# A change to a kernel

A Trainium2 kernel in raw Bass. Each change is traced through the code before it is run; then its result is given, and at the end why.

## The inputs

From the reference program:

~~~python
kernel_name = 'mk_conv_seq_d2_conv_nchw256_8c8d96'
~~~

The reference program's inputs, by name, type and shape:

~~~text
x: float32 [4, 256, 64, 64]
L0_conv_w1: float32 [128, 256, 7, 7]
L0_conv_b1: float32 [128]
L0_conv_w2: float32 [49, 128, 1, 1]
L0_conv_b2: float32 [49]
L1_conv_w1: float32 [64, 256, 1, 1]
L1_conv_g1: float32 [64]
L1_conv_b1: float32 [64]
L1_conv_w2: float32 [64, 64, 3, 3]
L1_conv_g2: float32 [64]
L1_conv_b2: float32 [64]
L1_conv_w3: float32 [256, 64, 1, 1]
L1_conv_g3: float32 [256]
L1_conv_b3: float32 [256]
~~~

## The kernel

This version passes the check below. Parts that the changes do not touch are left out, as marked.

~~~python
from contextlib import ExitStack
import numpy as np
import concourse.bass as bass
from concourse import mybir
F32 = mybir.dt.float32
F32R = mybir.dt.float32r
ALU = mybir.AluOpType
ACT = mybir.ActivationFunctionType
AX_X = mybir.AxisListType.X
P = 128
B, C, H, W = 4, 256, 64, 64
CB = C // P
# ... lines 13 to 17 left out
SPX = SH * SW
HALF = SPX // 2
# ... lines 20 to 22 left out
MID1 = 64
STEPS = 4 * B
# ... lines 25 to 59 left out
DRAIN = STEPS - LAG
# ... lines 61 to 79 left out
def build(nc, x, w1, b1, w2, b2, v1, g1, c1, v2, g2, c2, v3, g3, c3, out):
    bands = nc.dram_tensor("bands", (BANDS,), F32, kind="Internal").ap()
    x1_dram = nc.dram_tensor("x1_dram", (STEPS, CB, P, SPX), F32, kind="Internal").ap()
    y1_dram = nc.dram_tensor("y1_dram", (STEPS, MID1, SPX), F32, kind="Internal").ap()
    top = ExitStack()
    with top:
        def sem(name):
            return top.enter_context(nc.semaphore(name))
        def sb(stack, name, shape, dt=F32):
            return stack.enter_context(nc.sbuf_tensor(name, shape, dt))
# ... lines 90 to 95 left out
        stats1 = sb(top, "stats1", [MID1, 2 * STEPS, 6])
# ... lines 97 to 120 left out
        v1raw = sb(l0a, "v1raw", [MID1, C])
# ... lines 122 to 133 left out
        x1 = sb(l0b, "x1", [P, CB, HALF])
        x1_hi = sb(l0b, "x1_hi", [P, CB, HALF], F32R)
        x1_lo = sb(l0b, "x1_lo", [P, CB, HALF], F32R)
        y1 = sb(l0b, "y1", [MID1, 2, HALF])
        logit = sb(l0b, "logit", [P, 4, BANK])
        me = sb(l0b, "me", [P, BANK])
        mo = sb(l0b, "mo", [P, BANK])
        probs = sb(l0b, "probs", [P, 4, 4, KK])
        raw = sb(l0b, "raw", [P, NT, PXB])
        l0b.close()
        l0r.close()
        l0.close()
        l1 = ExitStack()
        y = sb(l1, "y", [P, 8, SPX])
        v2_hi = sb(l1, "v2_hi", [P, 6, P], F32R)
        v2_lo = sb(l1, "v2_lo", [P, 6, P], F32R)
        v3_hi = sb(l1, "v3_hi", [P, 2, C], F32R)
        v3_lo = sb(l1, "v3_lo", [P, 2, C], F32R)
        v3raw = sb(l1, "v3raw", [P, CB, 2, MID1])
        v2raw = sb(l1, "v2raw", [MID1, 2, MID1 * 9])
        stats = sb(l1, "stats", [P, 16, 6])
        mv = sb(l1, "mv", [P, 16])
        scale = sb(l1, "scale", [P, 4])
        shift = sb(l1, "shift", [P, 4])
        l0d = ExitStack()
        xq2 = sb(l0d, "xq2", [P, 4, CB, 8, W])
        xT2_hi = sb(l0d, "xT2_hi", [P, NT, C], F32R)
        xT2_lo = sb(l0d, "xT2_lo", [P, NT, C], F32R)
        band2_hi = sb(l0d, "band2_hi", [P, NT, WIN, SW], F32R)
        band2_lo = sb(l0d, "band2_lo", [P, NT, WIN, SW], F32R)
# ... lines 164 to 169 stand in the diff
        h2_lo = sb(h2s, "h2_lo", [P, 8, SPX], F32R)
        stats3 = sb(h2s, "stats3", [P, CB, 32, 6])
        h2s.close()
        h1_hi = sb(l1, "h1_hi", [P, B, 2, SH + 1, SW + 2], F32R)
        h1_lo = sb(l1, "h1_lo", [P, B, 2, SH + 1, SW + 2], F32R)
        x1in = sb(l1, "x1in", [P, X1_SLOTS, 4, SPX])
        l1.close()
        outs = [y[:, 4 * k:4 * k + 4, :].rearrange("p i e -> p (i e)").rearrange("p (r c) -> p r c", c=W) for k in range(2)]
        zeroed, consts, masked = sem("zeroed"), sem("consts"), sem("masked")
        small_loaded, bn_loaded, w1_loaded = sem("small_loaded"), sem("bn_loaded"), [sem("w1_loaded0"), sem("w1_loaded1")]
        bands_zero, edge_done = sem("bands_zero"), sem("edge_done")
        prep_pe, prep_dve = sem("prep_pe"), sem("prep_dve")
        weff_done, whi_done, wf_done, wlo_done = sem("weff_done"), sem("whi_done"), sem("wf_done"), sem("wlo_done")
        v1_hi_done, v1_lo_done = sem("v1_hi_done"), sem("v1_lo_done")
        wmade, wsum_hi_done, wsum_lo_done = sem("wmade"), sem("wsum_hi_done"), sem("wsum_lo_done")
        x_loaded = [sem(f"x_loaded{i}") for i in range(XBUFS)]
        pads_done, a_done, b_done, c_done = sem("pads_done"), sem("a_done"), sem("b_done"), sem("c_done")
        sig_dve, sig_pool, sig_step = sem("sig_dve"), sem("sig_pool"), sem("sig_step")
        sig_hi_done, sig_lo_done, chunk_done = sem("sig_hi_done"), sem("sig_lo_done"), sem("chunk_done")
        comb_done, spilled, add_done = sem("comb_done"), sem("spilled"), sem("add_done")
        max_done, sub_done, exp_done = sem("max_done"), sem("sub_done"), sem("exp_done")
        norm_done, probs_done = sem("norm_done"), sem("probs_done")
        scattered, raw_loaded = sem("scattered"), [sem("raw_loaded0"), sem("raw_loaded1")]
        bt_done, band_hi_done, band_lo_done = sem("bt_done"), sem("band_hi_done"), sem("band_lo_done")
        xq_loaded = [sem("xq_loaded0"), sem("xq_loaded1")]
        xq2_loaded = [sem(f"xq2_loaded{i}") for i in range(4)]
        xt_done, xT_hi_done, xT_lo_done = sem("xt_done"), sem("xT_hi_done"), sem("xT_lo_done")
# ... lines 197 to 203 stand in the diff
        relu1, h1_hi_done, h1_lo_done = sem("relu1"), sem("h1_hi_done"), sem("h1_lo_done")
        relu2, h2_hi_done, h2_lo_done, h2_lo_pool = sem("relu2"), sem("h2_hi_done"), sem("h2_lo_done"), sem("h2_lo_pool")
        c2_done, c2_copied, c2_stat = sem("c2_done"), sem("c2_copied"), sem("c2_stat")
        c3_done, c3_stat = sem("c3_done"), sem("c3_stat")
        f_done, f_added, f_out = sem("f_done"), sem("f_added"), sem("f_out")
        x1_back = [sem(f"x1_back{k}") for k in range(X1_SLOTS)]
        out_stored = [sem("out_stored0"), sem("out_stored1")]
        block = top.enter_context(nc.Block())
        def schedule(q):
            conv = q // 2 if q < 2 * PAIRS else None
            first = SLOTS * q
            image = q - LAG if 0 <= q - LAG < STEPS else None
            tail = q - LAG - 1 if 0 <= q - LAG - 1 < STEPS else None
            coming = q - LAG + 1 if 0 <= q - LAG + 1 < STEPS else None
            soft = q // 2 - 1 if q % 2 == 0 and 0 <= q // 2 - 1 < PAIRS else None
            return conv, first, image, tail, coming, soft
        def positions(flat, off, step):
            return bass.AP(tensor=flat.tensor, offset=flat.offset + off,
                           ap=[list(flat.ap[0]), [step, 4 * JN], [4 * JN * step, 8], [1, 2]])
        def packed(flat):
            return flat.rearrange("p (m g b) -> p m g b", g=8, b=2)
        def every_fourth(flat, t):
            return flat[:, 2 * t:2 * t + 8 * SH * JN - 6].rearrange("p (m b) -> p m b", b=2)[:, ::4, :]
        def xflat(i):
            return xbuf[:, i % XBUFS, :]
        def made(eng, k):
            eng.wait_ge(sig_pool if chunk_of(k)[1] in BY_POOL else sig_dve, signals(k))
        def split(k, i):
# ... lines 232 to 245 left out
        def wait_slot(eng, g, t):
# ... lines 247 to 250 left out
                    eng.wait_ge(chunk_done, NCHUNK)
            elif t >= 4:
                eng.wait_ge(unit_done, len(UNITS) * g + last_unit(t - 4) + 1)
            elif g:
                eng.wait_ge(unit_done, len(UNITS) * (g - 1) + last_unit(t + 4) + 1)
        def band_at(g, t):
            if g >= DRAIN:
                return band2_hi[:, t, :, :], band2_lo[:, t, :, :]
            return band_hi[:, t % 4, :, :], band_lo[:, t % 4, :, :]
        def xT_pair(g, pt):
            if g >= DRAIN:
                return xT2_hi[:, 2 * pt:2 * pt + 2, :], xT2_lo[:, 2 * pt:2 * pt + 2, :]
            at = (NT * g + 2 * pt) % XT_SLOTS
            return xT_hi[:, at:at + 2, :], xT_lo[:, at:at + 2, :]
        def wait_xT(eng, g, pt):
            if g >= DRAIN:
                if g > DRAIN:
                    eng.wait_ge(unit_done, len(UNITS) * (g - 1) + last_unit(2 * pt + 1) + 1)
                else:
                    eng.wait_ge(chunk_done, NCHUNK)
                return
            before = NT * g + 2 * pt + 1 - XT_SLOTS
            if before >= 0:
                eng.wait_ge(unit_done, len(UNITS) * (before // NT) + last_unit(before % NT) + 1)
        def late(g, h):
            return 2 * g + h >= 2 * DRAIN - 1
        def second(g, h):
            return g >= DRAIN and h == 1
        def psX(g, h):
# ... lines 280 to 285 stand in the diff
            return None if second(g, h) else 2 * g + h
        turns = []
        def take(kind, g, i):
            late = [t for t in turns if t[4]]
            now = (kind, g, i) == ("proj", DRAIN - 1, 1) or g >= DRAIN
            turns.append((kind, g, i, (2, 5, 6, 7)[len(late) % 4] if now else 5 + len(turns) % 3, now))
        for q in range(2 * PAIRS):
            conv, first, image, tail, coming, soft = schedule(q)
            for kind, of, i in (("band", image, 0), ("x", image, 0), ("band", image, 1), ("band", image, 2),
                                ("proj", tail, 1), ("x", image, 1), ("band", image, 3), ("band", image, 4),
                                ("x", image, 2), ("band", image, 5), ("band", image, 6), ("x", image, 3),
                                ("band", image, 7), ("proj", image, 0)):
                if of is not None:
                    take(kind, of, i)
        for g in range(DRAIN, STEPS):
            if g == DRAIN + 1:
                take("proj", g - 1, 1)
            for t in range(NT):
                if t % 2 == 0:
                    take("x", g, t // 2)
                if t == 2 and g != DRAIN + 1:
                    take("proj", g - 1, 1)
                take("band", g, t)
            take("proj", g, 0)
        take("proj", STEPS - 1, 1)
        turn_of = {t[0:3]: n for n, t in enumerate(turns)}
        def turn_bank(kind, g, i):
            return ps[:, turns[turn_of[kind, g, i]][3], :]
        def take_bank(eng, kind, g, i):
            n = turn_of[kind, g, i]
            held = [t for t in turns[0:n] if t[3] == turns[n][3]]
            if held:
# ... lines 318 to 320 left out
                elif before == "x":
                    eng.wait_ge(xT_lo_done, 4 * gb + ib + 1)
                else:
                    eng.wait_ge(y1_done, 2 * gb + ib + 1)
# ... lines 325 to 327 left out
            return turn_bank(kind, g, i)
# ... lines 329 to 338 left out
        def v2_of(rows, ty):
            at = (ty % 2) * 3 * MID1
            return psR[ty // 2][rows, at:at + 3 * MID1].rearrange("p (t m) -> p t m", m=MID1)
        def v2_blocks(v):
            even, odd = slice(0, MID1), slice(MID1, P)
# ... lines 344 to 346 left out
        def _(sp):
# ... lines 348 to 383 left out
            def load_xq(g, pt):
                if g == DRAIN + 1:
                    sp.wait_ge(chunk_done, NCHUNK)
                elif g > DRAIN + 1:
                    sp.wait_ge(xt_done, 4 * (g - 1) + pt + 1)
                elif pt >= 2:
                    sp.wait_ge(xt_done, 4 * g + pt - 1)
                elif g:
# ... lines 392 to 400 left out
                        sp.dma_start(xq[:, pt % 2, cb, :, :], src).then_inc(xq_loaded[pt % 2], 16)
            def spill(s, first):
                sp.wait_ge(comb_done, comb(s, C_ZERO - 1 if first == 1 else C_INF))
                if s:
                    sp.wait_ge(add_done, 2 * s)
                cols = slice(1, 3) if first == 1 else slice(0, 4, 3)
                sp.dma_start(up[0:P - 2, cols, :], logit[2:P, cols, 0:3 * KP]).then_inc(spilled, 16)
                sp.dma_start(dn[2:P, cols, :], logit[0:P - 2, cols, BANK - 3 * KP:BANK]).then_inc(spilled, 16)
            def scatter(s):
                sp.wait_ge(probs_done, s + 1)
                for h in range(2):
                    if s:
                        sp.wait_ge(raw_loaded[h], 16 * 2 * s)
                n = (K - 1) * SW + K
                for row in range(4):
                    dst = bass.AP(tensor=bands.tensor, offset=32 * row * PXSTRIDE + (row + 1) * SW - PAD,
                                  ap=[[TSTRIDE, P], [8 * PXSTRIDE + 1, 4], [1, n]])
                    sp.dma_start(dst, wide[:, :, row, 0:n]).then_inc(scattered, 16)
            def load_raw(g, h):
                sp.wait_ge(scattered, 64 * (g // 2 + 1))
                if g:
                    sp.wait_ge(bt_done, NT * (g - 1) + (5 if h == 0 else NT))
                else:
                    sp.wait_ge(chunk_done, 1)
                src = bass.AP(tensor=bands.tensor, offset=(8 * h + g % 2) * TSTRIDE,
                              ap=[[PXSTRIDE, P], [2 * TSTRIDE, 4], [1, PXB]])
                sp.dma_start(raw[:, 4 * h:4 * h + 4, :], src).then_inc(raw_loaded[h], 16)
            def store_y(g):
# ... lines 429 to 440 stand in the diff
                if soft is not None:
                    spill(soft, 0)
                if image is not None:
                    load_xq(image, 2)
                if q % 2 == 1 and conv is not None:
                    load_x(2 * conv + XBUFS)
                if tail is not None:
                    store_y(tail)
                if image is not None:
                    load_xq(image, 3)
                if soft is not None:
                    scatter(soft)
                if q % 2 == 1 and conv is not None:
                    load_x(2 * conv + 1 + XBUFS)
                    spill(conv, 1)
                if coming is not None:
                    load_xq(coming, 0)
                    load_raw(coming, 0)
                if coming is not None:
                    load_xq(coming, 1)
                    load_raw(coming, 1)
            def load_v():
                sp.wait_ge(chunk_done, NCHUNK)
                sp.wait_ge(comb_done, COMBOS * PAIRS)
                for g in range(2):
                    sp.dma_start(v3raw[:, :, g, :], v3.rearrange("(b p) m x y -> p b (m x y)", p=P)).then_inc(v_loaded, 16)
                    sp.dma_start(v2raw[:, g, :], v2.rearrange("o i y x -> o (i y x)")).then_inc(v_loaded, 16)
            for q in range(2 * PAIRS):
                half(q)
            spill(PAIRS - 1, 0)
            load_v()
            for pt in (2, 3):
                load_xq(DRAIN, pt)
            for pt in range(4):
                load_xq(DRAIN + 1, pt)
            store_y(DRAIN - 1)
            scatter(PAIRS - 1)
            for h in range(2):
                load_raw(DRAIN + 1, h)
            store_y(DRAIN)
            for h in range(2):
                for pt in (2 * h, 2 * h + 1):
                    load_xq(DRAIN + 2, pt)
                load_raw(DRAIN + 2, h)
            for i in range(4):
                load_y(i)
            store_y(DRAIN + 1)
            for i in range(4, STEPS - LAG):
                load_y(i)
            store_y(DRAIN + 2)
            for h in range(2):
                sp.wait_ge(x1_stored[h], 16 * STEPS)
            def load_x1(u):
                n, cb = u // 2, u % 2
# ... lines 495 to 501 stand in the diff
                store_out(sp, u)
                if u + X1_SLOTS < 8:
                    load_x1(u + X1_SLOTS)
            for k in range(2):
                sp.wait_ge(out_stored[k], 16 * 8)
        @block.gpsimd
        def _(pool):
            for t in (ident[:, :], gavg[:, :], up[:, :, :], dn[:, :, :], smx[:, :, :]):
                pool.memset(t, 0.0).then_inc(consts, 1)
            for t in (ones[:, :], inside[:, :, :]):
                pool.memset(t, 1.0).then_inc(consts, 1)
            pool.memset(bias[:, :], 0.0).then_inc(consts, 1)
            for c0, c1 in ((0, 2 * PAD), (2 * PAD + W, XC)):
                pool.memset(xbuf[:, :, 0:SH * XC].rearrange("p i (r c) -> p i r c", c=XC)[:, :, :, c0:c1], 0.0).then_inc(consts, 1)
            pool.memset(xbuf[:, :, SH * XC:XLEN], 0.0).then_inc(consts, 1)
            pool.wait_ge(consts, 11)
            puts = [(ident[:, :], 1.0, 0), (gavg[:, :], 0.5, 0), (gavg[:, :], 0.5, 64), (gavg[:, :], 0.5, -64)]
            for i, (t, value, off) in enumerate(puts):
                if i:
                    pool.wait_ge(masked, i)
                pool.affine_select(out=t, in_=t, compare_op=ALU.not_equal, fill=value, base=off, pattern=[[-1, P]],
                                   channel_multiplier=1).then_inc(masked, 1)
            pool.wait_ge(masked, len(puts))
            pool.memset(wide[:, :, :, :], 0.0).then_inc(zeroed, 1)
            def signal(k):
                s, point, cb = chunk_of(k)
                if point not in BY_POOL:
                    return
# ... lines 530 to 533 left out
                pool.tensor_tensor(whole[:, k % TBUFS, :].rearrange("p (m b) -> p m b", b=2), two[:, :, 1, :], two[:, :, 0, :],
                                   ALU.add if point == ONE else ALU.subtract).then_inc(sig_pool, 1)
# ... lines 536 to 562 left out
                if 0 < k < NCHUNK - RING + 2:
                    sig_lo(k + RING - 2)
                if 0 < k < NCHUNK - RING + 1:
                    signal(k + RING - 1)
                for i in range(2 * PAIRS):
                    if i and k == chunk_at(i // 2, TWO, i % 2) - RING + 4:
                        c_of(i)
                    if k == chunk_at(i // 2, INF, i % 2) - RING + 2:
                        pads(i)
            signal(1)
            sig_lo(0)
            signal(2)
            sig_lo(1)
            sig_lo(2)
            for i in range(5):
                filter_lo(i)
            c_of(0)
            for i in range(5, CB * len(WHOLES)):
                if i == 15:
                    sig_lo(3)
                    signal(4)
                filter_lo(i)
            for k in range(NCHUNK):
                slot(k)
            pool.wait_ge(chunk_done, NCHUNK)
            pool.wait_ge(sig_lo_done, NCHUNK)
            for t in (v2_hi, v2_lo, v3_hi, v3_lo):
                pool.memset(t[:, :, :].bitcast(F32), 0.0).then_inc(corners, 1)
# ... lines 591 to 596 stand in the diff
                for t in (h1_hi, h1_lo):
                    pool.memset(t[64 * a:64 * a + 64, :, :, e, 1:SW + 1].bitcast(F32), 0.0).then_inc(borders, 1)
            pool.wait_ge(borders, 4)
            for t in (h1_hi, h1_lo):
                for e in (0, SW + 1):
                    pool.memset(t[:, :, :, :, e:e + 1].bitcast(F32), 0.0).then_inc(borders, 1)
            for i in range(H2_DVE, 8):
                pool.wait_ge(h2_hi_done, i + 1)
                pool.tensor_tensor(h2_lo[:, i, :], y[:, i, :], h2_hi[:, i, :].bitcast(F32), ALU.subtract
                                   ).then_inc(h2_lo_pool, 1)
        @block.scalar
        def _(act):
            def copy(dst, src):
                return act.activation(dst, src, ACT.Copy)
            act.wait_ge(prep_pe, 3)
            for kb in range(CB):
                copy(v1pack[:, kb, 0:MID1], psXT[:, kb * MID1:(kb + 1) * MID1]).then_inc(v1_hi_done, 1)
            act.wait_ge(consts, 11)
            def sig_hi(k):
                made(act, k)
                if k >= RING:
                    act.wait_ge(chunk_done, k - RING + 1)
                copy(split(k, 0), positions(whole[:, k % TBUFS, :], 0, 2)).then_inc(sig_hi_done, 1)
            def whole_hi(i):
                cb, j = divmod(i, len(WHOLES))
                act.wait_ge(wmade, MADE[6] * cb + WHOLE_AT[j])
                copy(w_hi[:, cb, WHOLES[j], :], wsum[:, i % 3, :]).then_inc(wsum_hi_done, 1)
            for i in range(CB * K):
                cb, v = divmod(i, K)
                act.wait_ge(weff_done, i + 1)
                if v in DIRECT:
                    copy(w_hi[:, cb, DIRECT[v], :], psW[i % 4][:, 0:NF]).then_inc(whi_done, 1)
                if cb:
                    act.wait_ge(wmade, MADE[3] if v <= 3 else MADE[6])
                copy(wf[:, v, :], psW[i % 4][:, 0:NF]).then_inc(wf_done, 1)
# ... lines 632 to 643 left out
            def x_hi(g, h):
                act.wait_ge(unit_done, len(UNITS) * g + (5 if h == 0 else 10))
                if before_half(g, h):
                    act.wait_ge(y_done, before_half(g, h))
                for cb in range(CB):
                    copy(x1_of(g, h)[1][:, cb, :], psX(g, h)[cb]).then_inc(x1_hi_done, 1)
            def x_out(g, h):
                if g > DRAIN:
                    act.wait_ge(x1_stored[h], 16 * g)
                elif h == 1 and g < DRAIN:
                    act.wait_ge(x1_stored[0], 16 * (g + 1))
                elif h == 0 and g:
                    act.wait_ge(x1_stored[1], 16 * g)
                for cb in range(CB):
                    if late(g, h):
                        act.wait_ge(x1_lo_done, 4 * g + 2 * h + cb + 1)
                    copy(x1_of(g, h)[0][:, cb, :], psX(g, h)[cb]).then_inc(x1_done, 1)
                act.wait_ge(x1_done, 4 * g + 2 * h + 2)
                act.dma_start(x1_dram[g][:, :, h * HALF:(h + 1) * HALF].rearrange("b p e -> p b e"),
                              x1_of(g, h)[0][:, :, :]).then_inc(x1_stored[h], 16)
            def xT(g, pt):
                act.wait_ge(xt_done, 4 * g + pt + 1)
                wait_xT(act, g, pt)
                copy(xT_pair(g, pt)[0], turn_bank("x", g, pt).rearrange("p (t c) -> p t c", c=C)).then_inc(xT_hi_done, 1)
            def bandhi(g, t):
                act.wait_ge(bt_done, NT * g + t + 1)
                wait_slot(act, g, t)
                lo, hi = band_cols(t)
# ... lines 672 to 680 stand in the diff
                act.activation(probs[:, :, :, 1:KK], probs[:, :, :, 1:KK], ACT.Exp).then_inc(exp_done, 1)
            def half(q):
                conv, first, image, tail, coming, soft = schedule(q)
                for part in range(2 * SLOTS):
                    if part == 0 and tail is not None:
                        x_hi(tail, 1)
                        x_out(tail, 1)
                    if image is not None:
                        if part in (0, 2, 4):
                            bandhi(image, part // 2)
                        if part in (1, 5, 8):
                            xT(image, part // 3)
                        if part == 6:
                            bandhi(image, 3)
                        if part == 7:
                            bandhi(image, 4)
                        if part == 9:
                            bandhi(image, 5)
                        if part == 10:
                            bandhi(image, 6)
                        if part == 11:
                            x_hi(image, 0)
                            x_out(image, 0)
                    if part == 6 and tail is not None:
                        yhalf(tail, 1)
                    if part == 6 and soft is not None:
                        exponentials(soft)
                    if part == 12 and image is not None:
# ... lines 709 to 728 left out
                        exponentials(PAIRS - 1)
                    if t == 7:
                        x_hi(g, 0)
                    bandhi(g, t)
                x_out(g, 0)
                yhalf(g, 0)
            def prepare():
                act.wait_ge(corners, 4)
                act.wait_ge(vt_done, 2)
                for a in range(2):
                    rows = slice(64 * a, 64 * a + 64)
                    for dst, ty in v2_blocks(v2_hi)[3 * a:3 * a + 3]:
                        copy(dst, v2_of(rows, ty)).then_inc(v_hi_done, 1)
                    copy(v3_hi[rows, a, :], psR[1][rows, C:2 * C]).then_inc(v_hi_done, 1)
            for q in range(2 * PAIRS):
                half(q)
            for g in range(DRAIN, STEPS):
                drain(g)
            x_hi(STEPS - 1, 1)
            yhalf(STEPS - 1, 1)
            x_out(STEPS - 1, 1)
            def root(i, k):
                act.wait_ge(bn_dve, k)
                act.activation(mv[:, 8:10], mv[:, 6:8], ACT.Sqrt).then_inc(bn_act, 1)
            root(1, BN1_ROOT)
            act.wait_ge(bn_dve, BN1_END)
            act.wait_ge(y_loaded, 16 * (STEPS - LAG))
            act.wait_ge(unit_done, len(UNITS) * STEPS)
# ... lines 757 to 763 stand in the diff
                    copy(h1_part(h1_hi, i, a), y_part(i, a)).then_inc(h1_hi_done, 1)
            act.wait_ge(h1_lo_done, 16)
            for k in range(16):
                act.wait_ge(c2_done, k + 1)
                copy(y[:, k // 2, (k % 2) * HALF:(k % 2 + 1) * HALF], ps[:, k % 8, :]).then_inc(c2_copied, 1)
            root(2, BN2_ROOT)
            act.wait_ge(bn_dve, BN2_END)
            for i in range(8):
                if i == 0:
                    act.wait_ge(c2_copied, 16)
                act.activation(y[:, i, :], y[:, i, :], ACT.Relu, bias=shift[:, 1:2], scale=scale[:, 1:2]).then_inc(relu2, 1)
                act.wait_ge(relu2, i + 1)
                copy(h2_hi[:, i, :], y[:, i, :]).then_inc(h2_hi_done, 1)
            root(3, BN3_ROOT)
            act.wait_ge(bn_dve, BN3_END)
            for u in range(8):
                cb = u % 2
                for k in range(8):
                    h, a, b = k // 4, (k // 2) % 2, k % 2
                    act.wait_ge(f_added, 8 * u + k + 1)
                    if u >= 2 and k % 4 == 0:
                        act.wait_ge(out_stored[u % 2], 16 * (2 * (u // 2 - 1) + 2))
                    act.activation(outs[u % 2][:, 32 * h + a:32 * h + 32:2, b::2],
                                   x1in[:, u % X1_SLOTS, 2 * a + b, h * HALF:(h + 1) * HALF].rearrange("p (r c) -> p r c", c=SW),
                                   ACT.Relu, bias=shift[:, 2 + cb:3 + cb]).then_inc(f_out, 1)
        @block.tensor
        def _(pe):
            def mm3(dst, l_hi, l_lo, r_hi_, r_lo_, first, last, **kw):
# ... lines 792 to 797 left out
            for kb in range(CB):
                pe.transpose(psXT[:, kb * MID1:(kb + 1) * MID1], v1raw[:, kb * P:(kb + 1) * P],
                             ident[0:MID1, 0:MID1]).then_inc(prep_pe, 1)
# ... lines 801 to 865 left out
            def unit(g, i):
# ... lines 867 to 871 left out
                elif first and g:
# ... lines 873 to 886 left out
            def proj(g, h):
                bank = take_bank(pe, "proj", g, h)
# ... lines 889 to 895 left out
            def half(q):
                conv, first, image, tail, coming, soft = schedule(q)
                for part in range(2 * SLOTS + 1):
# ... lines 899 to 903 left out
                    if part == 5 and tail is not None:
                        proj(tail, 1)
                    if image is not None:
# ... lines 907 to 928 left out
                        if part == 14:
                            unit(image, 6)
                            proj(image, 0)
# ... lines 932 to 935 left out
            def drain(g):
                if g == DRAIN + 1:
                    proj(g - 1, 1)
                    prepare()
                for t in range(NT):
                    if t % 2 == 0:
                        x_T(g, t // 2)
                    if t == 2 and g != DRAIN + 1:
                        proj(g - 1, 1)
# ... lines 945 to 948 left out
                proj(g, 0)
                for i in (7, 8, 9):
                    unit(g, i)
            def prepare():
# ... lines 953 to 955 left out
                for k in range(2):
                    for t in range(6 - 3 * k):
                        mm = pe.transpose(psR[k][:, t * MID1:(t + 1) * MID1], v2raw[:, :, 6 * k + t::9],
                                          ident[0:MID1, 0:MID1])
# ... lines 960 to 965 left out
            for g in range(DRAIN, STEPS):
                drain(g)
            proj(STEPS - 1, 1)
# ... lines 969 to 972 left out
            pe.matmul(ps[:, 7, 0:2], gavg[0:MID1, :], mv[0:MID1, 0:2], start=True, stop=True).then_inc(bn_pe, 1)
# ... lines 974 to 993 left out
            def last(k, cb, a, sub, h):
                return mm3(ps[:, k % 8, :], v3_hi[:, a, cb * P:(cb + 1) * P], v3_lo[:, a, cb * P:(cb + 1) * P],
                           h2_hi[:, sub, h * HALF:(h + 1) * HALF], h2_lo[:, sub, h * HALF:(h + 1) * HALF], True, True)
            for k in range(64):
# ... lines 998 to 1000 left out
                elif k % 8 == 0:
# ... lines 1002 to 1014 left out
        def _(dve):
# ... lines 1016 to 1019 left out
            for i, cols in enumerate((ident[:, 14::16], ident[:, 0::16], ident[:, 0:16], ident[:, P - 16:P],
                                      ident[:, 15::16], ident[:, 1::16])):
                dve.tensor_reduce(edge[:, i:i + 1], cols, AX_X, ALU.add).then_inc(edge_done, 1)
            dve.wait_ge(edge_done, 6)
            dve.tensor_tensor(edge[:, 0:2], edge[:, 0:2], edge[:, 4:6], ALU.add).then_inc(edge_done, 1)
            dve.wait_ge(edge_done, 7)
            dve.tensor_scalar(edge[:, 0:4], edge[:, 0:4], -1.0, 1.0, ALU.mult, ALU.add).then_inc(edge_done, 1)
# ... lines 1027 to 1041 left out
            for kb in range(CB):
                minus(v1pack[:, kb, MID1:P], psXT[:, kb * MID1:(kb + 1) * MID1],
                      v1pack[:, kb, 0:MID1].bitcast(F32)).then_inc(v1_lo_done, 1)
# ... lines 1045 to 1048 left out
            def filter_op(out, factor, a, b):
                if counted[0]:
                    dve.wait_ge(wmade, counted[0])
                dve.scalar_tensor_tensor(out=out, in0=a, scalar=factor, in1=b, op0=ALU.mult, op1=ALU.add).then_inc(wmade, 1)
# ... lines 1053 to 1063 left out
            def signal(k):
# ... lines 1065 to 1072 left out
                def make(factor, a, b, done):
                    dve.scalar_tensor_tensor(out=dst, in0=a, scalar=factor, in1=b, op0=ALU.mult, op1=ALU.add).then_inc(done, 1)
# ... lines 1075 to 1085 left out
            def a_of(i):
# ... lines 1087 to 1090 left out
                dve.scalar_tensor_tensor(out=flat[:, 0:n], in0=flat[:, 0:n], scalar=-2.0, in1=flat[:, 2:n + 2],
                                         op0=ALU.mult, op1=ALU.add).then_inc(a_done, 1)
            def b_of(i):
# ... lines 1094 to 1097 left out
                dve.scalar_tensor_tensor(out=pairs2.rearrange("p (m c) -> p m c", c=4), in0=a, scalar=-0.25, in1=b,
                                         op0=ALU.mult, op1=ALU.add).then_inc(b_done, 1)
# ... lines 1100 to 1121 left out
            def combine(s, i):
# ... lines 1123 to 1134 left out
                elif i < C_HALF:
# ... lines 1136 to 1142 left out
                dve.scalar_tensor_tensor(out=dst, in0=m, scalar=factor, in1=src, op0=ALU.mult, op1=ALU.add).then_inc(comb_done, 1)
            def softmax_top(s):
                dve.wait_ge(spilled, 64 * (s + 1))
                dve.wait_ge(comb_done, COMBOS * (s + 1))
                for i, (t, r0) in enumerate(((up, 4), (dn, 3))):
# ... lines 1148 to 1150 left out
                    dve.scalar_tensor_tensor(out=part, in0=t[:, :, :], scalar=edge[:, i:i + 1], in1=part,
                                             op0=ALU.mult, op1=ALU.add).then_inc(add_done, 1)
# ... lines 1153 to 1161 left out
            def softmax_end(s):
                dve.wait_ge(exp_done, 2 * s + 2)
                m = smx[:, 0:2, :].rearrange("p i (w r) -> p i w r", r=4)
                dve.tensor_reduce(m[:, 0], probs[:, :, :, :], AX_X, ALU.add).then_inc(norm_done, 1)
                dve.wait_ge(norm_done, 3 * s + 1)
                dve.reciprocal(smx[:, 1, :], smx[:, 0, :]).then_inc(norm_done, 1)
                dve.wait_ge(norm_done, 3 * s + 2)
                part = me[:, 0:16 * K].rearrange("p (w r v) -> p w r v", r=4, v=K)
                dve.tensor_tensor(part, m[:, 1].unsqueeze(3).to_broadcast([P, 4, 4, K]),
                                  inside[:, :, :].unsqueeze(2).to_broadcast([P, 4, 4, K]), ALU.mult).then_inc(norm_done, 1)
                dve.wait_ge(norm_done, 3 * s + 3)
                if s:
                    dve.wait_ge(scattered, 64 * s)
                dve.tensor_tensor(wide.rearrange("p w r (u c) -> p (w r) u c", c=SW)[:, :, :, 0:K],
                                  probs.rearrange("p w r (u v) -> p (w r) u v", v=K),
                                  me[:, 0:16 * K].rearrange("p (m v) -> p m v", v=K).unsqueeze(2).to_broadcast([P, 16, K, K]),
                                  ALU.mult).then_inc(probs_done, 1)
            def x_lo(g, h):
                for cb in range(CB):
                    dve.wait_ge(x1_hi_done if late(g, h) else x1_done, 4 * g + 2 * h + cb + 1)
                    if cb == 0 and before_half(g, h):
                        dve.wait_ge(y_done, before_half(g, h))
                    minus(x1_of(g, h)[2][:, cb, :], psX(g, h)[cb], x1_of(g, h)[1][:, cb, :].bitcast(F32)).then_inc(x1_lo_done, 1)
            def xT(g, pt):
                dve.wait_ge(xT_hi_done, 4 * g + pt + 1)
                wait_xT(dve, g, pt)
                hi, lo = xT_pair(g, pt)
                minus(lo, turn_bank("x", g, pt).rearrange("p (t c) -> p t c", c=C), hi.bitcast(F32)).then_inc(xT_lo_done, 1)
            def bandlo(g, t):
                dve.wait_ge(band_hi_done, NT * g + t + 1)
                wait_slot(dve, g, t)
                lo, hi = band_cols(t)
                at = band_at(g, t)
                minus(by_fours(at[1][:, band_rows(t), :]), window_of(turn_bank("band", g, t)[:, lo:hi]),
# ... lines 1196 to 1204 stand in the diff
                          {0: (C_TWO, C_TWO + 1), 2: (C_TWO + 2, C_TWO + 3), 4: (C_HALF, C_HALF + 1, C_HALF + 2), 6: (C_HALF + 3,),
                           8: (C_MHALF, C_MHALF + 1), 10: (C_MHALF + 2, C_MHALF + 3), 12: (C_ZERO,)})
                for part in range(2 * SLOTS):
                    if part == 0 and soft is not None:
                        combine(soft, C_INF)
                    if part in (0, 7) and tail is not None:
                        y_out(tail, part // 7)
                    if image is not None:
                        if part in (1, 3, 5):
                            bandlo(image, part // 2)
                        if part in (2, 6, 9):
                            xT(image, (2, 6, 9).index(part))
                        if part in (7, 8):
                            bandlo(image, part - 4)
                        if part in (10, 11):
                            bandlo(image, part - 5)
                    if part == 2 and tail is not None:
                        x_lo(tail, 1)
                    if part == 12 and image is not None:
                        x_lo(image, 0)
                        xT(image, 3)
                    if conv is not None:
                        for i in combos.get(part, ()):
                            combine(conv, i)
                    if part == 4 and soft is not None:
                        softmax_top(soft)
                    if part == 7 and soft is not None:
                        softmax_end(soft)
# ... lines 1233 to 1274 left out
            for g in range(DRAIN, STEPS):
                drain(g)
            y_out(STEPS - 1, 0)
            x_lo(STEPS - 1, 1)
            y_out(STEPS - 1, 1)
            done = [0]
            def link(op):
                done[0] += 1
                op.then_inc(bn_dve, 1)
                dve.wait_ge(bn_dve, done[0])
            def affine(i, width, var, mean, gamma, beta, roots):
                link(dve.tensor_scalar(mv[:, 6:8], var, EPS, None, ALU.add))
                dve.wait_ge(bn_act, roots)
                sc, sh = scale[:, i:i + width], shift[:, i:i + width]
                link(dve.reciprocal(mv[:, 10:12], mv[:, 8:10]))
                link(dve.tensor_tensor(sc, mv[:, 10:10 + width], gamma, ALU.mult))
                link(dve.tensor_tensor(mv[:, 12:12 + width], mean, sc, ALU.mult))
                link(dve.tensor_tensor(sh, beta, mv[:, 12:12 + width], ALU.subtract))
            def norm(i, pes):
                link(dve.bn_aggr(mv[:, 0:2], stats[:, :, :].rearrange("p k e -> p (k e)")))
                dve.wait_ge(bn_pe, pes)
                link(dve.tensor_copy(mv[:, 2:3], ps[:, 7, 0:1]))
                link(dve.tensor_tensor(mv[:, 3:4], mv[:, 0:1], mv[:, 2:3], ALU.subtract))
                link(dve.scalar_tensor_tensor(out=mv[:, 4:5], in0=mv[:, 3:4], scalar=mv[:, 3:4], in1=mv[:, 1:2],
                                              op0=ALU.mult, op1=ALU.add))
                dve.wait_ge(bn_pe, pes + 1)
                link(dve.tensor_copy(mv[:, 5:6], ps[:, 7, 0:1]))
                affine(i, 1, mv[:, 5:6].to_broadcast([P, 2]), mv[:, 2:3], bn[:, 2 * i:2 * i + 1],
                       bn[:, 2 * i + 1:2 * i + 2], i + 1)
            dve.wait_ge(bn_loaded, 16 * 12)
            dve.wait_ge(y1_stat, 2 * STEPS)
            dve.wait_ge(x1_stored[0], 16 * STEPS)
            dve.wait_ge(x1_stored[1], 16 * STEPS)
            link(dve.bn_aggr(mv[0:MID1, 0:2], stats1[:, :, :].rearrange("p k e -> p (k e)")))
# ... lines 1309 to 1314 stand in the diff
                    minus(h1_part(h1_lo, i, a), y_part(i, a), h1_part(h1_hi, i, a).bitcast(F32)).then_inc(h1_lo_done, 1)
            for k in range(16):
                dve.wait_ge(c2_copied, k + 1)
                dve.bn_stats(stats[:, k, :], y[:, k // 2, (k % 2) * HALF:(k % 2 + 1) * HALF]).then_inc(c2_stat, 1)
            dve.wait_ge(c2_stat, 16)
            norm(1, 2)
            for i in range(H2_DVE):
                dve.wait_ge(h2_hi_done, i + 1)
                minus(h2_lo[:, i, :], y[:, i, :], h2_hi[:, i, :].bitcast(F32)).then_inc(h2_lo_done, 1)
            for k in range(64):
                dve.wait_ge(c3_done, k + 1)
                dve.bn_stats(stats3[:, k % 2, k // 2, :], ps[:, k % 8, :]).then_inc(c3_stat, 1)
            dve.wait_ge(c3_stat, 64)
            for cb in range(CB):
                link(dve.bn_aggr(mv[:, 2 * cb:2 * cb + 2], stats3[:, cb, :, :].rearrange("p k e -> p (k e)")))
            affine(2, 2, mv[:, 1:4:2], mv[:, 0:4:2], bn[:, 4:6], bn[:, 6:8], 3)
            for k in range(64):
                u, h, sub = k // 8, (k // 4) % 2, k % 4
                cb = u % 2
                if k % 8 == 0:
                    dve.wait_ge(x1_back[u % X1_SLOTS], 16 * (u // X1_SLOTS + 1))
                dve.wait_ge(f_done, k + 1)
                part = x1in[:, u % X1_SLOTS, sub, h * HALF:(h + 1) * HALF]
                dve.scalar_tensor_tensor(out=part, in0=ps[:, k % 8, :], scalar=scale[:, 2 + cb:3 + cb], in1=part,
                                         op0=ALU.mult, op1=ALU.add).then_inc(f_added, 1)
BN1_STAT, BN1_ROOT, BN1_END = 1, 3, 7
BN2_MEAN, BN2_VAR, BN2_ROOT, BN2_END = 8, 11, 13, 17
BN3_ROOT, BN3_END = 20, 24
_INS = ["x", "L0_conv_w1", "L0_conv_b1", "L0_conv_w2", "L0_conv_b2", "L1_conv_w1", "L1_conv_g1", "L1_conv_b1",
# ... lines 1344 to 1357 left out
~~~

## The check

Each version is built for the chip and then run in the instruction-level simulator with its race detector on. The run must end, and the outputs must be finite and agree with the reference within bounds. A version can fail by a data race, a semaphore race, a deadlock, NaN or inf, wrong values, a read of memory that it has not written, or a refusal by the build. The simulator fills memory that was never written with NaN and refuses most reads of bytes that still belong to an earlier tile.

## Change 1, to the kernel above

~~~diff
--- before.py
+++ after.py
@@ -164,6 +164,7 @@
         x1_2 = sb(l0d, "x1_2", [P, CB, HALF])
         x1_2_hi = sb(l0d, "x1_2_hi", [P, CB, HALF], F32R)
         x1_2_lo = sb(l0d, "x1_2_lo", [P, CB, HALF], F32R)
+        y1_2 = sb(l0d, "y1_2", [MID1, 2, HALF])
         l0d.close()
         h2s = ExitStack()
         h2_hi = sb(h2s, "h2_hi", [P, 8, SPX], F32R)
@@ -197,7 +198,7 @@
         unit_done, x1_hi_done, x1_done, x1_lo_done = sem("unit_done"), sem("x1_hi_done"), sem("x1_done"), sem("x1_lo_done")
         y_done, yhalf_done, y1_done = sem("y_done"), sem("yhalf_done"), sem("y1_done")
         y1_stat = sem("y1_stat")
-        x1_stored, y1_stored = [sem("x1_stored0"), sem("x1_stored1")], sem("y1_stored")
+        x1_stored, y1_stored = [sem("x1_stored0"), sem("x1_stored1")], [sem("y1_stored0"), sem("y1_stored1")]
         v_loaded = sem("v_loaded")
         y_loaded, borders, corners, vt_done, v_hi_done, v_lo_done = sem("y_loaded"), sem("borders"), sem("corners"), sem("vt_done"), sem("v_hi_done"), sem("v_lo_done")
         bn_dve, bn_pe, bn_act = sem("bn_dve"), sem("bn_pe"), sem("bn_act")
@@ -280,6 +281,8 @@
             return [ps[:, 0, :], ps[:, 1, :]] if second(g, h) else [ps[:, 3, :], ps[:, 4, :]]
         def x1_of(g, h):
             return (x1_2, x1_2_hi, x1_2_lo) if second(g, h) else (x1, x1_hi, x1_lo)
+        def y1_of(g):
+            return y1_2 if g >= DRAIN and g % 2 else y1
         def before_half(g, h):
             if g > DRAIN:
                 return 2 * g + h - 1
@@ -429,12 +432,12 @@
                 sp.wait_ge(y1_done, 2 * g + 2)
                 n, a, b = g // 4, (g // 2) % 2, g % 2
                 if g >= STEPS - LAG:
-                    sp.dma_start(y[64 * a:64 * a + 64, 2 * n + b, :], y1[:, :, :].rearrange("m h e -> m (h e)")).then_inc(y1_stored, 16)
+                    sp.dma_start(y[64 * a:64 * a + 64, 2 * n + b, :], y1_of(g)[:, :, :].rearrange("m h e -> m (h e)")).then_inc(y1_stored[g % 2], 16)
                 else:
-                    sp.dma_start(y1_dram[g], y1[:, :, :].rearrange("m h e -> m (h e)")).then_inc(y1_stored, 16)
+                    sp.dma_start(y1_dram[g], y1[:, :, :].rearrange("m h e -> m (h e)")).then_inc(y1_stored[g % 2], 16)
             def load_y(i):
                 n, a, b = i // 4, (i // 2) % 2, i % 2
-                sp.wait_ge(y1_stored, 16 * (i + 1))
+                sp.wait_ge(y1_stored[i % 2], 16 * (i // 2 + 1))
                 sp.dma_start(y[64 * a:64 * a + 64, 2 * n + b, :], y1_dram[i]).then_inc(y_loaded, 16)
             def half(q):
                 conv, first, image, tail, coming, soft = schedule(q)
@@ -495,7 +498,8 @@
                 sp.dma_start(x1in[:, u % X1_SLOTS, :, :], x1_dram[4 * n:4 * n + 4, cb].rearrange("s p e -> p s e")
                              ).then_inc(x1_back[u % X1_SLOTS], 16)
             sp.wait_ge(y1_stat, 2 * STEPS)
-            sp.wait_ge(y1_stored, 16 * STEPS)
+            for h in range(2):
+                sp.wait_ge(y1_stored[h], 16 * STEPS // 2)
             for u in range(X1_SLOTS):
                 load_x1(u)
             for u in range(8):
@@ -591,6 +595,7 @@
             pool.wait_ge(unit_done, len(UNITS) * STEPS)
             pool.wait_ge(y_done, 2 * STEPS)
             pool.wait_ge(x1_stored[1], 16 * STEPS)
+            pool.wait_ge(y1_stored[1], 16 * STEPS // 2)
             for i, (a, e) in enumerate(((1, 0), (0, SH))):
                 if i:
                     pool.wait_ge(borders, 2)
@@ -672,9 +677,11 @@
                 copy(by_fours(band_at(g, t)[0][:, band_rows(t), :]), window_of(turn_bank("band", g, t)[:, lo:hi])).then_inc(band_hi_done, 1)
             def yhalf(g, h):
                 act.wait_ge(y_done, 2 * g + h + 1)
-                if g:
-                    act.wait_ge(y1_stored, 16 * g)
-                copy(y1[:, h, :], turn_bank("proj", g, h)[MID1:P, :]).then_inc(yhalf_done, 1)
+                if g > DRAIN:
+                    act.wait_ge(y1_stored[g % 2], 16 * (g // 2))
+                elif 0 < g < DRAIN:
+                    act.wait_ge(y1_stored[(g - 1) % 2], 16 * ((g + 1) // 2))
+                copy(y1_of(g)[:, h, :], turn_bank("proj", g, h)[MID1:P, :]).then_inc(yhalf_done, 1)
             def exponentials(s):
                 act.wait_ge(sub_done, s + 1)
                 act.activation(probs[:, :, :, 0], smx[:, 1, :].rearrange("p (w r) -> p w r", r=4), ACT.Exp, scale=-1.0).then_inc(exp_done, 1)
@@ -757,7 +764,8 @@
             act.wait_ge(x1_stored[1], 16 * STEPS)
             for i in range(8):
                 if i == 6:
-                    act.wait_ge(y1_stored, 16 * STEPS)
+                    for h in range(2):
+                        act.wait_ge(y1_stored[h], 16 * STEPS // 2)
                 act.activation(y[:, i, :], y[:, i, :], ACT.Relu, bias=shift[:, 0:1], scale=scale[:, 0:1]).then_inc(relu1, 1)
                 act.wait_ge(relu1, i + 1)
                 for a in range(2):
@@ -1196,9 +1204,9 @@
                       by_fours(at[0][:, band_rows(t), :].bitcast(F32))).then_inc(band_lo_done, 1)
             def y_out(g, h):
                 dve.wait_ge(yhalf_done, 2 * g + h + 1)
-                dve.tensor_tensor(y1[:, h, :], turn_bank("proj", g, h)[0:MID1, :], y1[:, h, :], ALU.add).then_inc(y1_done, 1)
+                dve.tensor_tensor(y1_of(g)[:, h, :], turn_bank("proj", g, h)[0:MID1, :], y1_of(g)[:, h, :], ALU.add).then_inc(y1_done, 1)
                 dve.wait_ge(y1_done, 2 * g + h + 1)
-                dve.bn_stats(stats1[:, 2 * g + h, :], y1[:, h, :]).then_inc(y1_stat, 1)
+                dve.bn_stats(stats1[:, 2 * g + h, :], y1_of(g)[:, h, :]).then_inc(y1_stat, 1)
             def half(q):
                 conv, first, image, tail, coming, soft = schedule(q)
                 combos = ({10: (C_ONE,), 12: (C_SUM, C_DIFF)} if q % 2 == 0 else
@@ -1309,6 +1317,7 @@
             dve.wait_ge(bn_pe, 1)
             link(dve.tensor_scalar(mv[:, 2:4], ps[:, 7, 0:2], 2.0, None, ALU.mult))
             affine(0, 1, mv[:, 3:4].to_broadcast([P, 2]), mv[:, 2:3], bn[:, 0:1], bn[:, 1:2], 1)
+            dve.wait_ge(y1_stored[1], 16 * STEPS // 2)
             for i in range(8):
                 for a in range(2):
                     dve.wait_ge(h1_hi_done, 2 * i + a + 1)
~~~

### Trace

1. Hunks in order.
   - Adds `y1_2` [64, 2, HALF] at the end of `l0d`.
   - Makes `y1_stored` two semaphores.
   - Adds `y1_of(g)`.
   - `store_y` and `load_y` use the source and semaphore by parity.
   - The SP wait before `load_x1` covers both semaphores.
   - Pool gains a wait on `y1_stored[1]` before the border memsets of `h1_hi`/`h1_lo`.
   - ACT `yhalf` gets new waits and target.
   - ACT waits for both semaphores at i == 6.
   - DVE `y_out` works on `y1_of(g)`.
   - DVE waits on `y1_stored[1]` before writing `h1_lo`.

2. Constants. B = 4 gives STEPS = 16. SP stores DRAIN-1, DRAIN, DRAIN+1 and DRAIN+2, and `DRAIN = STEPS - LAG`, so LAG = 3 and DRAIN = 13. `y1_of` returns `y1_2` for g = 13 and 15, and `y1` for g = 0..12 and 14. The conv is on 64x64 split by parity, so SH = SW = 32, SPX = 1024 and HALF = 512.

3. Do the ACT waits count right?
   - g=1: semaphore 0 >= 16, the store of 0.
   - g=2: semaphore 1 >= 16, the store of 1.
   - g=3: semaphore 0 >= 32, the stores of 0 and 2.
   - g=12: semaphore 1 >= 96, the stores of 1, 3, ..., 11, six of them.
   - g=13: none, because `y1_2` holds no earlier y1.
   - g=14: semaphore 0 >= 112, the seven even stores 0..12.
   - g=15: semaphore 1 >= 112, the seven odd stores 1..13.

   Each threshold names exactly the last store out of the buffer being rewritten.

4. Can different increments meet one wait? Store 14 (semaphore 0) is issued once `y1_done` reaches 30, which needs `yhalf(14, ...)`, which waited for 112 on semaphore 0. Store 15 likewise needs 112 on semaphore 1. So two stores on one semaphore are never in flight together. The Trainium skill's DMA page warns of sharing one semaphore between flying DMAs; splitting by parity avoids it when 13 and 14 overlap. Store 13 needs `yhalf(13)`, which has no own wait, but ACT passed `y1_stored[1] >= 96` in `yhalf(12)`, so store 11 has landed. No mixing.

5. `load_y(i)` waits on `y1_stored[i % 2]` for 16 * (i // 2 + 1): i=0 gives 16 on 0, i=1 gives 16 on 1, i=12 gives 112 on 0. All match `y1_dram[i]`'s writer. End waits are 16 * 16 // 2 = 128 on each: eight even stores and eight odd ones. No deadlock: SP issues store 13 before 14, and 15 last, each depending only on PE, ACT and DVE progress of its own step.

6. Legality. `dve.tensor_tensor` takes one PSUM input and one SBUF input, output SBUF, and all start at partition 0 on the SBUF side. ACT copies PSUM to SBUF. Both forms are unchanged. `yhalf` writes both halves of `y1_2` before `y_out` reads them through `yhalf_done`, so nothing unwritten is read. What lay at the bytes of `y1_2` before g = 13 belongs to tensors whose declarations are partly left out; that side stays open.

7. Reuse of `y1` at g = 14 against `bn_stats` of 12: `yhalf(14, h)` follows work of step 13 on DVE, such as `bandlo` and `x_lo`, that follows `y_out(12, ...)` in DVE's FIFO. PE needs those results for `y_done` of 14. Closed by the chain through `y_done`. For `y1_2`, `yhalf(15)` against `bn_stats` of 13 has the same shape with step 14 between.

8. Which later tensor lies on `y1_2`? `l0d` closes, and `h1_hi` and `h1_lo` start from the same base on `l1`. Sizes in bytes per partition:
   - `xq2` 4*2*8*64*4 = 16384.
   - `xT2_hi` and `xT2_lo` 8*256*4 each = 16384.
   - `band2_*` 2*8*WIN*32*4 = 2048*WIN.
   - the three x1_2 tensors 3*4096 = 12288.

   So `y1_2` starts at 45056 + 2048*WIN. WIN is left out; a guess of 8 would give 61440..65536. `h1_hi` is 4*2*33*34*4 = 35904 bytes, so `h1_lo` spans 35904..71808. Any WIN of 12 or less starts `y1_2` inside `h1_lo`, and none reaches `h1_hi`. ACT's early `h1_hi` copies are therefore harmless. The added waits on Pool and DVE agree with this overlap.

9. Who touches `y1_2` last? At step 15: `y_out(15, 1)` does the add (`y1_done` 32), DVE waits for it, then `dve.bn_stats(stats1[:, 2 * g + h, :], y1_of(g)[:, h, :]).then_inc(y1_stat, 1)`. In parallel SP wakes on `sp.wait_ge(y1_done, 2 * g + 2)` = 32 and issues store 15. So there are two last readers: the DMA and `bn_stats`.

10. DVE's own `h1_lo` writes: DVE has `dve.wait_ge(y1_stat, 2 * STEPS)` before them and now `y1_stored[1] >= 128`. Both readers are covered.

11. Pool's `h1_lo` memsets: is `bn_stats` covered? Apart from waits on Pool's own `borders`, the complete list between the corner memsets and these is `unit_done`, `y_done` 32, `x1_stored[1]` 256 and `y1_stored[1]` 128.
   - `unit_done` and `y_done` come from PE, before `yhalf(15, 1)`.
   - `x1_stored[1]` at 256 comes from ACT's `x_out(15, 1)`, which waits for `x1_lo_done` 64; `x_lo(STEPS - 1, 1)` stands before `y_out(STEPS - 1, 1)` on DVE.
   - `y1_stored[1]` at 128 follows `y1_done` 32, the add, not `bn_stats`.

   None follows `y1_stat` 32. SP waits for `y1_stat` only before `load_x1`, after store 15, and Pool does not wait on that.

12. Do bytes really meet? With WIN = 8, `y1_2[:, 1, :]` is 63488..65536 on partitions 0-63, which is 27584..29632 inside `h1_lo`. Rows there are 136 bytes; row 203 begins at 27608. The memset of `t[:, :, :, :, e:e + 1]` covers column 0 of every row on all partitions, so it writes inside that range. Another WIN up to 12 shifts the range but still leaves rows inside. The memset on Pool and the `bn_stats` read on DVE conflict, with no semaphore between them. In time the store's roughly 2 µs completion likely lets `bn_stats` finish, but that is duration, not order.

13. Weighing. Counts, waits for the DMA and operands hold. The fault is the missing order between Pool's border memsets of `h1_lo` and the last `bn_stats` of `y1_2`. The values would probably be right, so the race detector is expected to report it first. Uncertainty remains in the hidden WIN and in the earlier owners of the new bytes. The forecast is a data race.

Verdict before the run: it fails with a data race (chance of passing: 23 in 100).

### Result

The version failed with a data race.

~~~text
RaceCondition: Single-core race (core 0)
WRITE(h1_lo) without proper synchronization with prior op READ(y1_2) which is DVE instruction #729, but this WRITE is only synchronized with DVE instructions through #728.
Prior Instruction I-11111 : DVE BNStats wait:S[y1_done]>=32 out=[dt.float32@stats1_set+186:[[192, 64], [1, 6]]] in=[dt.float32@y1_2_set+512:[[1024, 64], [1, 512]]]  update:S[y1_stat]++1
Current Instruction I-1142 :  PL Memset out=[dt.float32@h1_lo_set:[[8976, 128], [34, 264]]] mode=Const constant=0  update:S[borders]++1
~~~

## Trying a fix

Steps 9, 11 and 12 found this fault. DVE #729 is the `bn_stats` of `y1_2[:, 1, :]` at step 15, after `y1_done` 32; Pool's column memset of `h1_lo` (step 34, 264 rows) is ordered only through #728, the add. Pool needs `y1_stat` at 2 * STEPS.

~~~diff
--- before.py
+++ after.py
@@ -597,4 +597,5 @@
             pool.wait_ge(x1_stored[1], 16 * STEPS)
             pool.wait_ge(y1_stored[1], 16 * STEPS // 2)
+            pool.wait_ge(y1_stat, 2 * STEPS)
             for i, (a, e) in enumerate(((1, 0), (0, SH))):
                 if i:
~~~

`y1_stat` reaches 32 only when the last `bn_stats` completes, so both readers of `y1_2` precede every border memset on Pool. The count is exact, since `y_out` runs twice in each of 16 steps. DVE reaches it without waiting for the borders, so no cycle appears. ACT writes `h1_hi`, which lies below `y1_2`, and DVE already waits. Hidden earlier owners of the new bytes at step 13 remain the main risk, though the run got past them. Chance of passing: 88 in 100.

The patched version passed the check.

The run confirms in the simulator that the added wait removes the race and ends without deadlock; it was not run on a chip. The patch cures the fault and keeps both `y1` buffers. It gives up an overlap: the border memsets of `h1_hi`, which `y1_2` does not reach, can no longer run beside the last `bn_stats`.

## Why change 1 failed

The deciding rule is that the first writer of reused bytes must be ordered after every last reader, on whichever engine each reader runs. It follows from the code and the message. Before the change no `y1_2` lay under `h1_lo`, so Pool's waits had no `bn_stats` of it to cover. On a chip the engines run independently, so nothing orders the pair. The store's fixed cost of about 2 µs likely lets `bn_stats` finish first; not run.

The trace in hindsight. Steps 9 and 11 decided it, and step 12 named the column memset that the message reports. One side remark in step 12 is too wide: at a WIN of 12 the second half of `y1_2` would meet only the last 128 bytes of `h1_lo`, part of one row without its column 0, so no whole row would lie inside. The forecast did not rest on that case. A remark in step 5 is too narrow: the stores of 14 and 15 also depend on those of 12 and 13, through the waits in `yhalf`. SP issues those earlier, so no cycle follows.

Steps 8 and 12 rested on a guessed WIN of 8. The message confirms that the second half of `y1_2` meets column 0 of `h1_lo`, but not the value of WIN. Step 6 left the earlier owners of those bytes open, and step 7 leaned on PE and DVE lines left out. The patched version passed, which settles both for the simulator only.

To carry over. When a new buffer lies under a tensor reused later, list every last reader of it, and check that the first write of each engine to the shared bytes is ordered after each reader. A store's completion covers the producer it waited for, not a compute read running beside the store.
